# A change to a kernel

A Trainium2 kernel in raw Bass. Each change is traced through the code before it is run; then its result is given, and at the end why.

## The inputs

From the reference program:

~~~python
kernel_name = 'mk_gnn_resnorm_d2_gnn_r32_0ab05b'
~~~

The reference program's inputs, by name, type and shape:

~~~text
x: float32 [50000, 128]
src: int32 [50000]
dst: int32 [50000]
L0_gnn_W: float32 [128, 128]
L0_gnn_Wres: float32 [128, 128]
L0_gnn_gamma: float32 [128]
L0_gnn_beta: float32 [128]
L1_gnn_W_enc: float32 [128, 128]
L1_gnn_b_enc: float32 [128]
L1_gnn_msg_W1: float32 [2, 128, 256]
L1_gnn_msg_b1: float32 [2, 128]
L1_gnn_msg_W2: float32 [2, 128, 128]
L1_gnn_msg_b2: float32 [2, 128]
L1_gnn_upd_W: float32 [2, 128, 256]
L1_gnn_upd_b: float32 [2, 128]
L1_gnn_ln_g: float32 [2, 128]
L1_gnn_ln_b: float32 [2, 128]
L1_gnn_W_out: float32 [128, 128]
L1_gnn_b_out: float32 [128]
~~~

## The kernel

This version passes the check below. Parts that the changes do not touch are left out, as marked.

~~~python
from contextlib import ExitStack
import concourse.bass as bass
from concourse import mybir
F32, F16, I32 = mybir.dt.float32, mybir.dt.float16, mybir.dt.int32
ALU, ACT, AX = mybir.AluOpType, mybir.ActivationFunctionType, mybir.AxisListType
P = 128
N, E, D, L = 50000, 50000, 128, 2
J = 4
CH = P * J
NC = -(-N // CH)
NPAD = NC * CH
LAST = (N - (NC - 1) * CH) // J
COLS = NC * J
TP = 392
EFULL = E // TP
EREST = E - EFULL * TP
G = 4
NG = TP // G
TRASH = NPAD
AGG = NPAD + P
EPS = 1e-5
class Mem:
    def semaphore(self, nc, name):
        self.sems.append(nc.alloc_semaphore(self.tag + name))
        return self.sems[-1]
def chunk(table, c):
    return table[bass.ds(c * CH, CH), :].rearrange("(p j) d -> p (j d)", j=J)
# ... lines 28 to 40 left out
def each_group(eng, body):
# ... lines 42 to 44 left out
    with eng.Fori(1, turns - 1) as i:
        for h in range(2):
            body(i * 2 + h, h, i)
    for h in range(2):
        body(NG - 2 + h, h, turns - 1)
def is_first(turn):
    return isinstance(turn, int) and turn == 0
def is_last(c):
    return isinstance(c, int) and c == NC - 1
def parts(c):
# ... lines 55 to 74 stand in the diff
        with nc.Block() as block:
            @block.sync
            def _(sp):
                sp.wait_ge(s_pad, 1)
                for k, v in enumerate((a["src"], a["dst"])):
# ... lines 80 to 93 stand in the diff
                               allow_small_or_imprecise_dtypes=True).then_inc(s_iota, 1)
                nc.gpsimd.iota(m.lane[:], pattern=[[0, 1]], base=TRASH, channel_multiplier=1,
                               allow_small_or_imprecise_dtypes=True).then_inc(s_iota, 1)
                nc.gpsimd.memset(m.ident[:], 1.0).then_inc(s_const, 1)
                nc.gpsimd.memset(m.upper[:], 1.0).then_inc(s_const, 1)
                pool.wait_ge(s_const, 2)
                nc.gpsimd.affine_select(out=m.ident[:], in_=m.ident[:], compare_op=ALU.is_equal, fill=0.0, base=0,
                                        pattern=[[1, P]], channel_multiplier=-1).then_inc(s_const, 1)
                nc.gpsimd.affine_select(out=m.upper[:], in_=m.upper[:], compare_op=ALU.is_gt, fill=0.0, base=0,
                                        pattern=[[1, P]], channel_multiplier=-1).then_inc(s_const, 1)
            @block.vector
            def _(dve):
                links = [0]
                def link(ins):
                    links[0] += 1
# ... lines 109 to 168 stand in the diff
        sb = lambda n, s, d: ctx.enter_context(nc.sbuf_tensor(m.tag + n, s, d))
        nat = sb("nat", [P, 9, P], F32)
        wt = sb("wt", [P, 9, P], F32)
# ... lines 172 to 175 left out
        ps_t = ctx.enter_context(nc.psum_tensor(m.tag + "ps_t", [P, 3, 512], F32))
        ps_w = ctx.enter_context(nc.psum_tensor(m.tag + "ps_w", [P, 5, 512], F32))
        s_w, s_t, s_c, s_m, s_k = sem("s_w"), sem("s_t"), sem("s_c"), sem("s_m"), sem("s_k")
# ... lines 179 to 192 left out
        with nc.Block() as block:
            @block.sync
            def _(sp):
                for to, what in loads:
                    sp.dma_start(to, what).then_inc(s_w, 16)
                sp.wait_ge(s_w, 16 * len(loads))
            @block.tensor
            def _(pe):
                pe.wait_ge(s_w, 16 * len(loads))
                for k in range(9):
                    last = nc.tensor.transpose(ps_t[:, k // 4, (k % 4) * P:(k % 4 + 1) * P], nat[:, k, :], m.ident[:])
                last.then_inc(s_t, 1)
                pe.wait_ge(s_c, 1)
                p3 = lambda l: wt[:, 4 * l:4 * l + 3, :].rearrange("p k d -> p (k d)")
                nc.tensor.matmul(ps_w[:, 0, 0:384], wenc[:], p3(0), start=True, stop=True)
                nc.tensor.matmul(ps_w[:, 1, 0:384], spread[:, 0, :], p3(0), start=True, stop=True)
                nc.tensor.matmul(ps_w[:, 2, 0:384], spread[:, 1, :], p3(1), start=True, stop=True)
                nc.tensor.matmul(ps_w[:, 3, 0:128], spread[:, 2, :], wt[:, 8, :], start=True, stop=True)
                for l in range(L):
                    nc.tensor.matmul(ps_w[:, 4, l * 256:l * 256 + 128], w2[:, l, :], wt[:, 4 * l + 3, :], start=True, stop=True)
                    last = nc.tensor.matmul(ps_w[:, 4, l * 256 + 128:l * 256 + 256], spread[:, 3 + l, :], wt[:, 4 * l + 3, :],
                                            start=True, stop=True)
                last.then_inc(s_m, 1)
            @block.vector
            def _(dve):
# ... lines 218 to 222 left out
                for k in range(9):
                    at = ps_t[:, k // 4, (k % 4) * P:(k % 4 + 1) * P]
                    if k % 4 == 2:
                        last = nc.vector.tensor_tensor(wt[:, k, :], at, m.ident[:], ALU.add)
                    else:
                        last = nc.vector.tensor_copy(wt[:, k, :], at)
# ... lines 229 to 235 left out
                for l in range(L):
# ... lines 237 to 240 left out
                    last = nc.vector.tensor_tensor(m.bu[:, l, :], ps_w[:, 1 + l, 256:384], rows[:, 2 * l + 1, :], ALU.add)
# ... lines 242 to 245 left out
def scale_stage(nc, m, x):
    R = 4
    with ExitStack() as ctx:
        sem = lambda n: m.semaphore(nc, n)
        sb = lambda n, s, d: ctx.enter_context(nc.sbuf_tensor(m.tag + n, s, d))
# ... lines 251 to 253 left out
        with nc.Block() as block:
            @block.sync
            def _(sp):
                def load(c, b, turn):
                    if not is_first(turn):
                        sp.wait_ge(s_h, c + (1 - R))
                    sp.dma_start(xin[0:parts(c), b, :], chunk_rows(x, c)).then_inc(s_x[b], 16)
                each_chunk(sp, R, load)
            @block.scalar
            def _(act):
                def store(c, b, turn):
                    act.wait_ge(s_h, c + 1)
                    act.dma_start(chunk(m.table_h, c), h[:, b, :]).then_inc(s_out[b], 16)
                each_chunk(act, R, store)
                for b in range(R):
                    act.wait_ge(s_out[b], 16 * slot_uses(R, b))
            @block.vector
            def _(dve):
                def scale(c, b, turn):
                    k = parts(c)
                    dve.wait_ge(s_x[b], turn * 16 + 16)
                    if not is_first(turn):
                        dve.wait_ge(s_out[b], turn * 16)
                    rows = lambda t: t[0:k, b, :].rearrange("p (j d) -> p j d", j=J)
                    nc.vector.tensor_tensor(rows(h), rows(xin),
# ... lines 279 to 285 stand in the diff
        sb = lambda n, s, d: ctx.enter_context(nc.sbuf_tensor(m.tag + n, s, d))
        pb = lambda n, s, d: ctx.enter_context(nc.psum_tensor(m.tag + n, s, d))
        U = 2 * G
        rows = sb("rows", [P, K, U, D], F32)
        gidx = sb("gidx", [P, K, U], I32)
        sidx = sb("sidx", [P, U], I32)
        dcol = sb("dcol", [P, U], F32)
        same = sb("same", [P, U, P], F32)
        later = sb("later", [P, U, P], F32)
        count = sb("count", [P, U], F32)
        keep = sb("keep", [P, U], F32)
        total = sb("total", [P, U, D], F32)
        ps_d = pb("ps_d", [P, 2, G * P], F32)
        ps_m = pb("ps_m", [P, 2, G * P], F32)
        s_row = [[sem(f"s_row{k}_{u}") for u in range(U)] for k in range(K)]
# ... lines 301 to 308 stand in the diff
                    u = h * G + j
                    nc.gpsimd.indirect_dma_start(
                        out=rows[:, k, u, :], out_offset=None, in_=tables[k][:, :],
                        in_offset=bass.IndirectOffsetOnAxis(ap=gidx[:, k, u:u + 1], axis=0)).then_inc(s_row[k][u], 16)
                pool.wait_ge(s_gidx, 1)
                for j in range(G):
                    for k in range(K):
                        gather(k, 0, j)
                def group(g, h, turn):
                    more = not (isinstance(g, int) and g == NG - 1)
# ... lines 319 to 342 left out
            def _(dve):
# ... lines 344 to 350 left out
                def group(g, h, turn):
# ... lines 352 to 357 left out
                    for j in range(G):
                        u = h * G + j
                        last = nc.vector.tensor_scalar(same[:, u, :], ps_d[:, h, j * P:(j + 1) * P], dcol[:, u:u + 1], None,
# ... lines 361 to 365 left out
                    if first_layer:
# ... lines 367 to 380 left out
                        nc.vector.tensor_scalar(sidx[:, now], count[:, now], m.lane[:], None, ALU.add).then_inc(s_keep, 1)
                        dve.wait_ge(s_keep, g * 4 + 4)
                        nc.vector.tensor_copy(m.target[:, bass.ds(g * G, G)], sidx[:, now]).then_inc(s_sidx, 1)
                    else:
                        nc.vector.tensor_copy(sidx[:, now], m.target[:, bass.ds(g * G, G)]).then_inc(s_sidx, 1)
                    if not (isinstance(g, int) and g == NG - 1):
                        if not (isinstance(g, int) and g == 0):
                            dve.wait_ge(s_same, g * G)
                        give_dcol(g + 1, 1 - h)
                    for j in range(G):
                        u = h * G + j
                        for k in range(K):
                            dve.wait_ge(s_row[k][u], turn * 16 + 16)
                        if K == 2:
# ... lines 395 to 401 stand in the diff
                    if K == 2:
                        for j in range(G):
                            u = h * G + j
                            act.wait_ge(s_sum, g * G + (j + 1))
                            nc.scalar.activation(rows[:, 0, u, :], rows[:, 0, u, :], ACT.Relu).then_inc(s_msg, 1)
                    act.wait_ge(s_merged, g + 1)
                    for j in range(G):
                        u = h * G + j
                        if not is_first(turn):
# ... lines 411 to 416 stand in the diff
                    pe.wait_ge(s_dcol, g + 1)
                    if not (isinstance(g, int) and g < 2):
                        pe.wait_ge(s_same, g * G - G)
                    for j in range(G):
                        u = h * G + j
# ... lines 422 to 428 stand in the diff
                        pe.wait_ge(s_total, g * G - G)
                    for j in range(G):
                        u = h * G + j
                        pe.wait_ge(s_same, g * G + (j + 1))
                        if K == 2:
                            pe.wait_ge(s_msg, g * G + (j + 1))
                        else:
                            pe.wait_ge(s_row[0][u], turn * 16 + 16)
# ... lines 437 to 442 stand in the diff
    end = (NC - 1 + min(lags)) // 2
    def straight(steps_from, steps_to):
        for s in range(steps_from, steps_to):
            for body, lag in steps:
                if 0 <= s - lag < NC:
                    body(s - lag, (s - lag) % 2, (s - lag) // 2)
    straight(0, 2 * first)
    with eng.Fori(first, end) as i:
        for b in range(2):
            for body, lag in steps:
                body(i * 2 + (b - lag), (b - lag) % 2, i + (b - lag) // 2)
    straight(2 * end, NC + max(lags))
def conv_stage(nc, m, x):
    with ExitStack() as ctx:
        sem = lambda n: m.semaphore(nc, n)
        sb = lambda n: ctx.enter_context(nc.sbuf_tensor(m.tag + n, [P, 2, CH], F32))
        pb = lambda n: ctx.enter_context(nc.psum_tensor(m.tag + n, [P, 2, CH], F32))
        sum_a, sum_b, xin, agg, agg_t, x_t, relu_t, g_t = (sb(n) for n in ("sum_a", "sum_b", "xin", "agg", "agg_t", "x_t", "relu_t", "g_t"))
        ps_a, ps_x, ps_g, ps_r = (pb(n) for n in ("ps_a", "ps_x", "ps_g", "ps_r"))
        s_sa, s_sb, s_x, s_store = ([sem(f"{n}{b}") for b in range(2)] for n in ("s_sa", "s_sb", "s_x", "s_store"))
        s_pair, s_agg, s_flip_a, s_flip_x, s_agg_t, s_x_t = (sem(n) for n in ("s_pair", "s_agg", "s_flip_a", "s_flip_x", "s_agg_t", "s_x_t"))
        s_conv, s_res, s_relu, s_g, s_stat, s_pad = (sem(n) for n in ("s_conv", "s_res", "s_relu", "s_g", "s_stat", "s_pad"))
        rows = lambda t: t.rearrange("p (j d) -> p j d", j=J)
        with nc.Block() as block:
            @block.sync
            def _(sp):
                sp.wait_ge(s_pad, 1)
                def load(c, b, turn):
                    if not is_first(turn):
                        sp.wait_ge(s_agg, c - 1)
                    sp.dma_start(sum_a[:, b, :], chunk(m.sums[0], c)).then_inc(s_sa[b], 16)
                    sp.dma_start(sum_b[:, b, :], chunk(m.sums[1], c)).then_inc(s_sb[b], 16)
                    if not is_first(turn):
                        sp.wait_ge(s_flip_x, c - 1)
                    sp.dma_start(xin[0:parts(c), b, :], chunk_rows(x, c)).then_inc(s_x[b], 16)
# ... lines 478 to 484 stand in the diff
            def _(pool):
                def pair(c, b, turn):
                    pool.wait_ge(s_sa[b], turn * 16 + 16)
                    pool.wait_ge(s_sb[b], turn * 16 + 16)
                    nc.gpsimd.tensor_tensor(sum_a[:, b, :], sum_a[:, b, :], sum_b[:, b, :], ALU.add).then_inc(s_pair, 1)
                pipelined(pool, [(pair, 0)])
            @block.vector
            def _(dve):
                nc.vector.memset(xin[:], 0.0).then_inc(s_pad, 1)
                def scale(c, b, turn):
# ... lines 495 to 499 left out
                def copy_x(c, b, turn):
# ... lines 501 to 504 left out
                def add(c, b, turn):
                    dve.wait_ge(s_res, c + 1)
                    dve.wait_ge(s_relu, c + 1)
                    if not is_first(turn):
                        dve.wait_ge(s_store[b], turn * 16)
                        dve.wait_ge(s_stat, c - 1)
                    nc.vector.scalar_tensor_tensor(out=g_t[:, b, :], in0=ps_r[:, b, :], scalar=0.0, in1=relu_t[:, b, :],
                                                   op0=ALU.max, op1=ALU.add).then_inc(s_g, 1)
                def stats(c, b, turn):
                    dve.wait_ge(s_g, c + 1)
                    if is_last(c):
                        for j in range(J):
                            last = nc.vector.bn_stats(m.stats[:, c + j, :], g_t[:, b, j * P:j * P + LAST])
# ... lines 518 to 524 stand in the diff
                    act.wait_ge(s_flip_a, c + 1)
                    if not is_first(turn):
                        act.wait_ge(s_conv, c - 1)
                    nc.scalar.copy(agg_t[:, b, :], ps_a[:, b, :]).then_inc(s_agg_t, 1)
                def relu(c, b, turn):
                    act.wait_ge(s_conv, c + 1)
                    if not is_first(turn):
                        act.wait_ge(s_g, c - 1)
                    nc.scalar.activation(relu_t[:, b, :], ps_g[:, b, :], ACT.Relu).then_inc(s_relu, 1)
                pipelined(act, [(copy_agg, 0), (relu, 1)])
            @block.tensor
            def _(pe):
                def flip(c, b, turn):
                    pe.wait_ge(s_x[b], turn * 16 + 16)
                    if not is_first(turn):
                        pe.wait_ge(s_x_t, c - 1)
                    for j in range(J):
                        last = nc.tensor.transpose(ps_x[:, b, j * P:(j + 1) * P], xin[:, b, j * P:(j + 1) * P], m.ident[:])
                    last.then_inc(s_flip_x, 1)
                    pe.wait_ge(s_agg, c + 1)
                    if not is_first(turn):
                        pe.wait_ge(s_agg_t, c - 1)
                    for j in range(J):
                        last = nc.tensor.transpose(ps_a[:, b, j * P:(j + 1) * P], agg[:, b, j * P:(j + 1) * P], m.ident[:])
                    last.then_inc(s_flip_a, 1)
                def products(c, b, turn):
                    pe.wait_ge(s_x_t, c + 1)
                    if not is_first(turn):
                        pe.wait_ge(s_g, c - 1)
                    nc.tensor.matmul(ps_r[:, b, :], m.wres[:], x_t[:, b, :], start=True, stop=True).then_inc(s_res, 1)
                    pe.wait_ge(s_agg_t, c + 1)
                    if not is_first(turn):
                        pe.wait_ge(s_relu, c - 1)
                    nc.tensor.matmul(ps_g[:, b, :], m.w0[:], agg_t[:, b, :], start=True, stop=True).then_inc(s_conv, 1)
                pipelined(pe, [(flip, 0), (products, 1)])
def node_stage(nc, m, x, out, layer):
    conv, final = layer < 0, layer == L - 1
    nxt = layer + 1
    with ExitStack() as ctx:
        sem = lambda n: m.semaphore(nc, n)
        sems = lambda n: [sem(f"{n}{b}") for b in range(2)]
        sb = lambda n: ctx.enter_context(nc.sbuf_tensor(m.tag + n, [P, 2, CH], F32))
        small = lambda n, k: ctx.enter_context(nc.sbuf_tensor(m.tag + n, [P, 2, J, k], F32))
        in_a, in_b, in_c = sb("in_a"), sb("in_b"), sb("in_c")
        y, z, z_t, flat_t = sb("y"), sb("z"), sb("z_t"), sb("flat_t")
        p_out, q_out, b_out, extra = sb("p_out"), sb("q_out"), sb("b_out"), sb("extra")
        v, res = sb("v"), sb("res")
        st, mv, rstd = small("st", 6), small("mv", 2), small("rstd", 1)
        st2, mv2, rstd2 = small("st2", 6), small("mv2", 2), small("rstd2", 1)
# ... lines 574 to 577 left out
        s_store = {k: sems(f"s_store_{k}") for k in "xpqb"}
# ... lines 579 to 585 left out
        with nc.Block() as block:
            @block.sync
            def _(sp):
                if conv:
                    sp.wait_ge(s_pad, 1)
                def load(c, b, turn):
                    again = not is_first(turn)
                    if conv:
                        if again:
                            sp.wait_ge(s_lift, c - 1)
                        sp.dma_start(in_a[:, b, :], m.table_g[bass.ds(c * P, P), :]).then_inc(s_a[b], 16)
                        if again:
                            sp.wait_ge(s_y, c - 1)
                        sp.dma_start(in_b[0:parts(c), b, :], chunk_rows(x, c)).then_inc(s_b[b], 16)
                    else:
                        if again:
                            sp.wait_ge(s_flip, c - 1)
                        sp.dma_start(in_a[:, b, :], chunk(m.sums[2 * nxt], c)).then_inc(s_a[b], 16)
                        sp.dma_start(in_b[:, b, :], chunk(m.sums[2 * nxt + 1], c)).then_inc(s_b[b], 16)
# ... lines 605 to 614 stand in the diff
                        sp.dma_start(chunk_rows(out, c), res[0:parts(c), b, :]).then_inc(s_store["b"][b], 16)
                        return
                    if conv:
                        sp.wait_ge(s_norm, c * J + J)
                        sp.dma_start(chunk(m.table_x1, c), z[:, b, :]).then_inc(s_store["x"][b], 16)
                    sp.wait_ge(s_out_p, c * 2 + 2)
# ... lines 621 to 627 stand in the diff
            @block.gpsimd
            def _(pool):
                def pair(c, b, turn):
                    pool.wait_ge(s_a[b], turn * 16 + 16)
                    pool.wait_ge(s_b[b], turn * 16 + 16)
                    nc.gpsimd.tensor_tensor(in_a[:, b, :], in_a[:, b, :], in_b[:, b, :], ALU.add).then_inc(s_pair, 1)
                def add_extra(c, b, turn):
                    if final:
                        pool.wait_ge(s_store["x"][b], turn * 16 + 16)
                        nc.gpsimd.tensor_tensor(rows(extra[:, b, :]), rows(extra[:, b, :]), over_j(m.bout[:]), ALU.add).then_inc(s_extra, 1)
                        return
                    if not is_first(turn):
                        pool.wait_ge(s_out_b, c * 2 - 2)
                    nc.gpsimd.tensor_tensor(rows(extra[:, b, :]), over_j(m.ub2[:, nxt, :]),
                                            m.deg[:, 1, bass.ds(c * J, J)].unsqueeze(2).to_broadcast([P, J, D]), ALU.mult).then_inc(s_extra_m, 1)
                    pool.wait_ge(s_extra_m, c + 1)
                    nc.gpsimd.tensor_tensor(rows(extra[:, b, :]), rows(extra[:, b, :]), over_j(m.bu[:, nxt, :]), ALU.add).then_inc(s_extra, 1)
                def store_q(c, b, turn):
# ... lines 646 to 652 stand in the diff
                        pool.wait_ge(s_store["q"][b], 16 * slot_uses(2, b))
            @block.scalar
            def _(act):
                if conv:
                    act.wait_ge(s_coef, 1)
                    nc.scalar.activation(coef[:, 2:3], coef[:, 1:2], ACT.Sqrt, bias=m.eps[:]).then_inc(s_coef, 1)
                    act.wait_ge(s_coef, 6)
                def head(c, b, turn):
                    again = not is_first(turn)
# ... lines 662 to 672 left out
                def root(mv, rstd, s_aggr, s_std):
                    def body(c, b, turn):
                        act.wait_ge(s_aggr, c * J + J)
                        nc.scalar.activation(rstd[:, b, :, :], mv[:, b, :, 1:2], ACT.Sqrt, bias=m.eps[:]).then_inc(s_std, 1)
                    return body
                def copy_z(c, b, turn):
                    act.wait_ge(s_flip_z, c + 1)
                    if not is_first(turn):
                        act.wait_ge(s_proj_q if final else s_proj, c - 1 if final else c * 2 - 2)
                    nc.scalar.copy(z_t[:, b, :], ps_t[:, 0, :]).then_inc(s_z_t, 1)
                def evacuate_q(c, b, turn):
                    act.wait_ge(s_proj_q, c + 1)
# ... lines 685 to 692 stand in the diff
                    again = not is_first(turn)
                    pe.wait_ge(s_lift if conv else s_pair, c + 1)
                    if again:
                        pe.wait_ge(s_y if conv else s_sum_t, c - 1)
                    what = flat_t if conv else in_a
                    for j in range(J):
                        last = nc.tensor.transpose(ps_in[:, b, j * P:(j + 1) * P], what[:, b, j * P:(j + 1) * P], m.ident[:])
                    last.then_inc(s_flip, 1)
                def update(c, b, turn):
# ... lines 702 to 704 left out
                    for j in range(J):
                        last = nc.tensor.matmul(ps_u[:, 0, j * D:(j + 1) * D], flat_t[:, b, j * P:(j + 1) * P], m.uw[:, layer, :],
                                                start=True, stop=True)
                    last.then_inc(s_upd, 1)
                def flip_z(c, b, turn):
# ... lines 710 to 712 left out
                    for j in range(J):
                        last = nc.tensor.transpose(ps_t[:, 0, j * P:(j + 1) * P], z[:, b, j * P:(j + 1) * P], m.ident[:])
                    last.then_inc(s_flip_z, 1)
                def project(c, b, turn):
                    pe.wait_ge(s_z_t, c + 1)
                    if not is_first(turn):
                        pe.wait_ge(s_v if final else s_out_q, c - 1)
                    for j in range(J):
                        w = m.wout[:] if final else m.wproj[:, nxt, D:2 * D]
                        last = nc.tensor.matmul(ps_q[:, b, j * D:(j + 1) * D], z_t[:, b, j * P:(j + 1) * P], w, start=True, stop=True)
                    last.then_inc(s_proj_q, 1)
                    if final:
                        return
                    for h in range(2):
                        if not (isinstance(c, int) and c == 0):
                            pe.wait_ge(s_out_b, c * 2 + (h - 1))
                        for k in range(2):
                            j = 2 * h + k
                            last = nc.tensor.matmul(ps_pb[:, h, k * 2 * D:(k + 1) * 2 * D], z_t[:, b, j * P:(j + 1) * P],
# ... lines 732 to 738 stand in the diff
                    links = [0]
                    def link(ins):
                        links[0] += 1
                        ins.then_inc(s_coef, 1)
                        dve.wait_ge(s_coef, links[0])
                    nc.vector.memset(in_b[:], 0.0).then_inc(s_pad, 1)
                    link(nc.vector.bn_aggr(coef[:, 0:2], m.stats[:].rearrange("p c s -> p (c s)")))
# ... lines 746 to 751 left out
                def make_y(c, b, turn):
# ... lines 753 to 776 left out
                def measure_y(c, b, turn):
                    measure(y, st, mv, s_y, s_stat, s_aggr, c, b)
                def norm_y(c, b, turn):
# ... lines 780 to 785 left out
                def evacuate(c, b, turn):
                    for h in range(2):
# ... lines 788 to 795 left out
                        nc.vector.tensor_tensor(rows(p_out[:, b, :])[:, two, :], both[:, :, 0, :],
                                                m.bp[:, nxt, :].unsqueeze(1).to_broadcast([P, 2, D]), ALU.add).then_inc(s_out_p, 1)
                        nc.vector.tensor_tensor(rows(b_out[:, b, :])[:, two, :], both[:, :, 1, :],
                                                rows(extra[:, b, :])[:, two, :], ALU.add).then_inc(s_out_b, 1)
                def make_v(c, b, turn):
                    dve.wait_ge(s_proj_q, c + 1)
                    dve.wait_ge(s_extra, c + 1)
                    nc.vector.tensor_tensor(v[:, b, :], ps_q[:, b, :], extra[:, b, :], ALU.add).then_inc(s_v, 1)
                def measure_v(c, b, turn):
                    measure(v, st2, mv2, s_v, s_stat2, s_aggr2, c, b)
                def norm_v(c, b, turn):
                    def free():
# ... lines 808 to 815 stand in the diff
    m.table_h, m.table_x1 = table("table_h", NPAD, D), table("table_x1", NPAD, D)
    m.table_g = table("table_g", NC * P, CH)
    m.table_p, m.table_q, m.table_b = ([table(f"table_{k}{l}", NPAD, D) for l in range(L)] for k in "pqb")
    m.sums = [table(f"sums{k}", AGG, D) for k in range(2 * (L + 1))]
    with ExitStack() as ctx:
        sb = lambda n, s, d=F32: ctx.enter_context(nc.sbuf_tensor(n, s, d))
        m.edge, m.gather = sb("edge", [P, 2, TP], I32), sb("gather", [P, 2, TP], I32)
        m.target, m.dstf = sb("target", [P, TP], I32), sb("dstf", [P, TP])
        m.deg, m.norm = sb("deg", [P, 2, COLS]), sb("norm", [P, 2, COLS])
        m.ident, m.upper, m.lane, m.eps = sb("ident", [P, P]), sb("upper", [P, P]), sb("lane", [P, 1]), sb("eps", [P, 1])
# ... lines 826 to 831 stand in the diff
            make(nc, m, *args)
            nc.clear_and_free_semaphores(m.sems)
            nc.all_engine_barrier()
# ... lines 835 to 845 stand in the diff
    import concourse.bacc as bacc
    from concourse.bass_utils import run_bass_kernel_spmd as run
    nc = bacc.Bacc("TRN2", target_bir_lowering=False, num_devices=1)
# ... lines 849 to 853 left out
    out = nc.dram_tensor("out_0", (N, D), F32, kind="ExternalOutput").ap()
    build(nc, a, out)
    return run(nc, [arrays], core_ids=[0]).results[0]["out_0"]
~~~

## The check

Each version is built for the chip and then run in the instruction-level simulator with its race detector on. The run must end, and the outputs must be finite and agree with the reference within bounds. A version can fail by a data race, a semaphore race, a deadlock, NaN or inf, wrong values, a read of memory that it has not written, or a refusal by the build. The simulator fills memory that was never written with NaN and refuses most reads of bytes that still belong to an earlier tile. The race detector takes semaphore waits and drains, with what follows from them, as order. Queue order serves between TensorE's matmuls and transposes, except in the row-tile case below; on another engine it does not order a compute instruction's write after an earlier compute instruction's read, whatever the distance. It also counts as data races, when nothing orders them, two engines on one PSUM bank and 32-partition quadrant, reads included; two matmuls from different row tiles of one tiling mode into one bank and quadrant; and two Pool instructions in which different Q7 cores both read or both write the same 16 partitions, the cores being counted from each operand's start partition. A wait on an engine's compute instruction covers its earlier compute instructions. Most reads of SBUF or PSUM bytes last written under another tensor's name are refused, padding included.

## Change 1, to the kernel above

~~~diff
--- before.py
+++ after.py
@@ -55,20 +55,33 @@
     return LAST if is_last(c) else P
 def slot_uses(ring, b):
     return len(range(b, NC, ring))
+def zero_tables(m, eng, tables, done):
+    dmas = 0
+    for table in tables:
+        flat = table.rearrange("n d -> (n d)")
+        for at in range(0, AGG * D, P * 2048):
+            k = min(P * 2048, AGG * D - at)
+            eng.dma_start(flat[at:at + k].rearrange("(p f) -> p f", p=P), m.zeros[:, 0:k // P]).then_inc(done, 16)
+            dmas += 1
+    eng.wait_ge(done, 16 * dmas)
+def one_hot(nc, m, k, tile, low, high):
+    nc.vector.tensor_scalar(low, m.iota[:, 0:P], m.bins[:, 2 * k, bass.ds(tile, 1)], None, ALU.is_equal)
+    return nc.vector.tensor_scalar(high, m.iota[:], m.bins[:, 2 * k + 1, bass.ds(tile, 1)], None, ALU.is_equal)
+def finish_degrees(nc, m, dve, k, ps_hist, s_root):
+    nc.vector.tensor_copy(m.deg[:, k, :], ps_hist[:, 0:COLS])
+    nc.vector.tensor_scalar(m.norm[:, k, :], ps_hist[:, 0:COLS], 1.0, None, ALU.max).then_inc(s_root, 1)
+    dve.wait_ge(s_root, 2)
+    nc.vector.reciprocal(m.norm[:, k, :], m.norm[:, k, :])
 def setup_stage(nc, m, a):
     with ExitStack() as ctx:
         sem = lambda n: m.semaphore(nc, n)
         sb = lambda n, s, d: ctx.enter_context(nc.sbuf_tensor(m.tag + n, s, d))
         pb = lambda n, s, d: ctx.enter_context(nc.psum_tensor(m.tag + n, s, d))
         iota_f = sb("iota_f", [P, COLS], F32)
-        iota_h = sb("iota_h", [P, COLS], F16)
         ints = sb("ints", [P, 4, TP], I32)
-        bins = sb("bins", [P, 4, TP], F32)
         low = sb("low", [P, 2, 8, P], F16)
         high = sb("high", [P, 2, 8, COLS], F16)
-        zero_h = sb("zero_h", [P, COLS], F16)
-        zeros = sb("zeros", [P, 2048], F32)
-        ps_hist = pb("ps_hist", [P, 2, 512], F32)
+        ps_hist = pb("ps_hist", [P, 512], F32)
         s_pad, s_edges, s_iota, s_const = sem("s_pad"), sem("s_edges"), sem("s_iota"), sem("s_const")
         s_zero, s_zeroed = sem("s_zero"), sem("s_zeroed")
         s_chain, s_hot, s_counted, s_root = sem("s_chain"), sem("s_hot"), sem("s_counted"), sem("s_root")
@@ -80,14 +93,7 @@
                     sp.dma_start(m.edge[0:EFULL, k, :], v[0:EFULL * TP].rearrange("(p t) -> p t", t=TP)).then_inc(s_edges, 16)
                     sp.dma_start(m.edge[EFULL:P, k, 0:EREST], v[EFULL * TP:E].rearrange("(p t) -> p t", p=1)).then_inc(s_edges, 16)
                 sp.wait_ge(s_zero, 1)
-                dmas = 0
-                for table in m.sums:
-                    flat = table.rearrange("n d -> (n d)")
-                    for at in range(0, AGG * D, P * 2048):
-                        k = min(P * 2048, AGG * D - at)
-                        sp.dma_start(flat[at:at + k].rearrange("(p f) -> p f", p=P), zeros[:, 0:k // P]).then_inc(s_zeroed, 16)
-                        dmas += 1
-                sp.wait_ge(s_zeroed, 16 * dmas)
+                zero_tables(m, sp, m.sums[0:2], s_zeroed)
             @block.gpsimd
             def _(pool):
                 nc.gpsimd.iota(iota_f[:], pattern=[[1, COLS]], base=0, channel_multiplier=0,
@@ -109,60 +115,56 @@
                     ins.then_inc(s_chain, 1)
                     dve.wait_ge(s_chain, links[0])
                 nc.vector.memset(m.edge[:], -1).then_inc(s_pad, 1)
-                nc.vector.memset(zeros[:], 0.0).then_inc(s_zero, 1)
+                nc.vector.memset(m.zeros[:], 0.0).then_inc(s_zero, 1)
                 nc.vector.memset(m.eps[:], EPS)
-                link(nc.vector.memset(zero_h[:], 0.0))
+                link(nc.vector.memset(m.zero_h[:], 0.0))
                 dve.wait_ge(s_edges, 64)
                 for k in range(2):
                     v = m.edge[:, k, :]
                     nc.vector.tensor_scalar(m.gather[:, k, :], v, 0, None, ALU.max)
                     link(nc.vector.tensor_scalar(ints[:, 0, :], v, 2, 127, ALU.arith_shift_right, ALU.bitwise_and))
-                    link(nc.vector.tensor_copy(bins[:, 2 * k, :], ints[:, 0, :]))
+                    link(nc.vector.tensor_copy(m.bins[:, 2 * k, :], ints[:, 0, :]))
                     link(nc.vector.tensor_scalar(ints[:, 1, :], v, 9, 2, ALU.arith_shift_right, ALU.arith_shift_left))
                     link(nc.vector.tensor_scalar(ints[:, 2, :], v, 3, None, ALU.bitwise_and))
                     link(nc.vector.tensor_tensor(ints[:, 3, :], ints[:, 1, :], ints[:, 2, :], ALU.add))
-                    link(nc.vector.tensor_copy(bins[:, 2 * k + 1, :], ints[:, 3, :]))
+                    link(nc.vector.tensor_copy(m.bins[:, 2 * k + 1, :], ints[:, 3, :]))
                 link(nc.vector.tensor_copy(m.dstf[:], m.edge[:, 1, :]))
                 dve.wait_ge(s_iota, 2)
-                link(nc.vector.tensor_copy(iota_h[:], iota_f[:]))
+                link(nc.vector.tensor_copy(m.iota[:], iota_f[:]))
                 def one_hots(i, first):
-                    for k in range(2):
+                    for h in range(2):
                         if not first:
-                            dve.wait_ge(s_counted, i * 2 + (k - 1))
+                            dve.wait_ge(s_counted, i * 2 + (h - 1))
                         for u in range(8):
-                            nc.vector.tensor_scalar(low[:, k, u, :], iota_h[:, 0:P], bins[:, 2 * k, bass.ds(i * 8 + u, 1)],
-                                                    None, ALU.is_equal)
-                            last = nc.vector.tensor_scalar(high[:, k, u, :], iota_h[:], bins[:, 2 * k + 1, bass.ds(i * 8 + u, 1)],
-                                                           None, ALU.is_equal)
+                            last = one_hot(nc, m, 0, i * 16 + (8 * h + u), low[:, h, u, :], high[:, h, u, :])
                         last.then_inc(s_hot, 1)
                 one_hots(0, True)
-                with dve.Fori(1, TP // 8) as i:
+                with dve.Fori(1, TP // 16) as i:
                     one_hots(i, False)
-                dve.wait_ge(s_counted, 2 * (TP // 8) + 1)
-                for k in range(2):
-                    nc.vector.tensor_copy(m.deg[:, k, :], ps_hist[:, k, 0:COLS])
-                    last = nc.vector.tensor_scalar(m.norm[:, k, :], ps_hist[:, k, 0:COLS], 1.0, None, ALU.max)
-                last.then_inc(s_root, 1)
-                dve.wait_ge(s_root, 2)
-                nc.vector.reciprocal(m.norm[:], m.norm[:])
+                dve.wait_ge(s_counted, TP // 8 - 2)
+                for u in range(8):
+                    last = one_hot(nc, m, 0, TP - 8 + u, low[:, 0, u, :], high[:, 0, u, :])
+                last.then_inc(s_hot, 1)
+                dve.wait_ge(s_counted, TP // 8 + 1)
+                finish_degrees(nc, m, dve, 0, ps_hist, s_root)
             @block.scalar
             def _(act):
                 act.wait_ge(s_root, 1)
-                nc.scalar.activation(m.norm[:], m.norm[:], ACT.Sqrt).then_inc(s_root, 1)
+                nc.scalar.activation(m.norm[:, 0, :], m.norm[:, 0, :], ACT.Sqrt).then_inc(s_root, 1)
             @block.tensor
             def _(pe):
                 pe.wait_ge(s_chain, 1)
-                for k in range(2):
-                    nc.tensor.matmul(ps_hist[:, k, 0:COLS], zero_h[:, 0:P], zero_h[:], start=True, stop=False)
-                with pe.Fori(0, TP // 8) as i:
-                    for k in range(2):
-                        pe.wait_ge(s_hot, i * 2 + (k + 1))
-                        for u in range(8):
-                            last = nc.tensor.matmul(ps_hist[:, k, 0:COLS], low[:, k, u, :], high[:, k, u, :], start=False, stop=False)
-                        last.then_inc(s_counted, 1)
-                for k in range(2):
-                    last = nc.tensor.matmul(ps_hist[:, k, 0:COLS], zero_h[:, 0:P], zero_h[:], start=False, stop=True)
-                last.then_inc(s_counted, 1)
+                nc.tensor.matmul(ps_hist[:, 0:COLS], m.zero_h[:, 0:P], m.zero_h[:], start=True, stop=False)
+                def count(turn, h):
+                    pe.wait_ge(s_hot, turn + 1)
+                    for u in range(8):
+                        last = nc.tensor.matmul(ps_hist[:, 0:COLS], low[:, h, u, :], high[:, h, u, :], start=False, stop=False)
+                    last.then_inc(s_counted, 1)
+                with pe.Fori(0, TP // 16) as i:
+                    for h in range(2):
+                        count(i * 2 + h, h)
+                count(TP // 8 - 1, 0)
+                nc.tensor.matmul(ps_hist[:, 0:COLS], m.zero_h[:, 0:P], m.zero_h[:], start=False, stop=True).then_inc(s_counted, 1)
 def weight_stage(nc, m, a):
     with ExitStack() as ctx:
         sem = lambda n: m.semaphore(nc, n)
@@ -279,7 +281,7 @@
                                             m.norm[0:k, 0, bass.ds(c * J, J)].unsqueeze(2).to_broadcast([k, J, D]),
                                             ALU.mult).then_inc(s_h, 1)
                 each_chunk(dve, R, scale)
-def edge_stage(nc, m, tables, sums, first_layer):
+def edge_stage(nc, m, tables, sums, later_sums, first_layer):
     K = len(tables)
     with ExitStack() as ctx:
         sem = lambda n: m.semaphore(nc, n)
@@ -301,8 +303,15 @@
         s_add = [sem("s_add_even"), sem("s_add_odd")]
         s_gidx, s_sidx, s_dcol, s_drow, s_same = sem("s_gidx"), sem("s_sidx"), sem("s_dcol"), sem("s_drow"), sem("s_same")
         s_sum, s_msg, s_merged, s_total, s_go = sem("s_sum"), sem("s_msg"), sem("s_merged"), sem("s_total"), sem("s_go")
-        s_count, s_keep, s_masked = sem("s_count"), sem("s_keep"), sem("s_masked")
+        s_count, s_keep = sem("s_count"), sem("s_keep")
+        low, high = sb("low", [P, U, P], F16), sb("high", [P, U, COLS], F16)
+        ps_hist = pb("ps_hist", [P, 512], F32)
+        s_hot, s_counted, s_root, s_zeroed = sem("s_hot"), sem("s_counted"), sem("s_root"), sem("s_zeroed")
         with nc.Block() as block:
+            @block.sync
+            def _(sp):
+                if first_layer:
+                    zero_tables(m, sp, later_sums, s_zeroed)
             @block.gpsimd
             def _(pool):
                 def gather(k, h, j):
@@ -395,7 +404,16 @@
                             nc.vector.tensor_tensor(rows[:, 0, u, :], rows[:, 0, u, :], rows[:, 1, u, :], ALU.add).then_inc(s_sum, 1)
                     if not one_before_last:
                         give_gidx(g + 2, h)
+                    if first_layer:
+                        if not is_first(turn):
+                            dve.wait_ge(s_counted, g - 1)
+                        for j in range(G):
+                            last = one_hot(nc, m, 1, g * G + j, low[:, h * G + j, :], high[:, h * G + j, :])
+                        last.then_inc(s_hot, 1)
                 each_group(dve, group)
+                if first_layer:
+                    dve.wait_ge(s_counted, NG + 1)
+                    finish_degrees(nc, m, dve, 1, ps_hist, s_root)
             @block.scalar
             def _(act):
                 def group(g, h, turn):
@@ -411,6 +429,9 @@
                             act.wait_ge(s_add[j % 2], g * 32 + (16 * (j // 2) - 48))
                         nc.scalar.copy(total[:, u, :], ps_m[:, h, j * P:(j + 1) * P]).then_inc(s_total, 1)
                 each_group(act, group)
+                if first_layer:
+                    act.wait_ge(s_root, 1)
+                    nc.scalar.activation(m.norm[:, 1, :], m.norm[:, 1, :], ACT.Sqrt).then_inc(s_root, 1)
             @block.tensor
             def _(pe):
                 def spread_targets(g, h):
@@ -422,7 +443,16 @@
                         last = nc.tensor.transpose(ps_d[:, h, j * P:(j + 1) * P], dcol[:, u:u + 1].to_broadcast([P, P]), m.ident[:])
                     last.then_inc(s_drow, 1)
                 spread_targets(0, 0)
+                if first_layer:
+                    nc.tensor.matmul(ps_hist[:, 0:COLS], m.zero_h[:, 0:P], m.zero_h[:], start=True, stop=False)
+                def count(g, h):
+                    pe.wait_ge(s_hot, g + 1)
+                    for u in range(h * G, h * G + G):
+                        last = nc.tensor.matmul(ps_hist[:, 0:COLS], low[:, u, :], high[:, u, :], start=False, stop=False)
+                    last.then_inc(s_counted, 1)
                 def group(g, h, turn):
+                    if first_layer and not (isinstance(g, int) and g == 0):
+                        count(g - 1, 1 - h)
                     if not (isinstance(g, int) and g == NG - 1):
                         spread_targets(g + 1, 1 - h)
                     if not is_first(turn):
@@ -437,6 +467,9 @@
                         last = nc.tensor.matmul(ps_m[:, h, j * P:(j + 1) * P], same[:, u, :], rows[:, 0, u, :], start=True, stop=True)
                     last.then_inc(s_merged, 1)
                 each_group(pe, group)
+                if first_layer:
+                    count(NG - 1, 1)
+                    nc.tensor.matmul(ps_hist[:, 0:COLS], m.zero_h[:, 0:P], m.zero_h[:], start=False, stop=True).then_inc(s_counted, 1)
 def pipelined(eng, steps):
     lags = [lag for _, lag in steps]
     first = (2 + max(lags) + 1) // 2
@@ -478,7 +511,7 @@
                 def store(c, b, turn):
                     sp.wait_ge(s_g, c + 1)
                     sp.dma_start(m.table_g[bass.ds(c * P, P), :], g_t[:, b, :]).then_inc(s_store[b], 16)
-                pipelined(sp, [(load, 0), (store, 2)])
+                pipelined(sp, [(load, 0), (store, 3)])
                 for b in range(2):
                     sp.wait_ge(s_store[b], 16 * slot_uses(2, b))
             @block.gpsimd
@@ -518,7 +551,7 @@
                     else:
                         last = nc.vector.bn_stats(m.stats[:, bass.ds(c, 1), :].rearrange("p o s -> p (o s)"), g_t[:, b, :])
                     last.then_inc(s_stat, 1)
-                pipelined(dve, [(scale, 0), (copy_x, 0), (add, 1), (stats, 1)])
+                pipelined(dve, [(scale, 0), (copy_x, 0), (add, 2), (stats, 2)])
             @block.scalar
             def _(act):
                 def copy_agg(c, b, turn):
@@ -605,10 +638,10 @@
                         if again:
                             sp.wait_ge(s_y, c - 1)
                         sp.dma_start(in_c[:, b, :], chunk(m.table_b[layer], c)).then_inc(s_c[b], 16)
-                        if final:
-                            if again:
-                                sp.wait_ge(s_v, c - 1)
-                            sp.dma_start(extra[:, b, :], chunk(m.table_x1, c)).then_inc(s_store["x"][b], 16)
+                def load_x1(c, b, turn):
+                    if not is_first(turn):
+                        sp.wait_ge(s_v, c - 1)
+                    sp.dma_start(extra[:, b, :], chunk(m.table_x1, c)).then_inc(s_store["x"][b], 16)
                 def store(c, b, turn):
                     if final:
                         sp.wait_ge(s_res, c * J + J)
@@ -621,7 +654,7 @@
                     sp.dma_start(chunk(m.table_p[nxt], c), p_out[:, b, :]).then_inc(s_store["p"][b], 16)
                     sp.wait_ge(s_out_b, c * 2 + 2)
                     sp.dma_start(chunk(m.table_b[nxt], c), b_out[:, b, :]).then_inc(s_store["b"][b], 16)
-                pipelined(sp, [(load, 0), (store, 2)])
+                pipelined(sp, [(load, 0)] + ([(load_x1, 3), (store, 6)] if final else [(store, 5)]))
                 for b in range(2):
                     for k in ("b",) if final else ("x", "p", "b") if conv else ("p", "b"):
                         sp.wait_ge(s_store[k][b], 16 * slot_uses(2, b))
@@ -646,7 +679,7 @@
                     pool.wait_ge(s_out_q, c + 1)
                     pool.sem_inc(s_go, 1)
                     pool.dma_start(chunk(m.table_q[nxt], c), q_out[:, b, :]).then_inc(s_store["q"][b], 16)
-                steps = ([] if conv else [(pair, 0)]) + [(add_extra, 0)] + ([] if final else [(store_q, 2)])
+                steps = ([] if conv else [(pair, 0)]) + [(add_extra, 3)] + ([] if final else [(store_q, 5)])
                 pipelined(pool, steps)
                 if not final:
                     for b in range(2):
@@ -685,8 +718,8 @@
                     if not is_first(turn):
                         act.wait_ge(s_store["q"][b], turn * 16)
                     nc.scalar.copy(q_out[:, b, :], ps_q[:, b, :]).then_inc(s_out_q, 1)
-                pipelined(act, [(head, 0), (copy_z, 1), (root(mv, rstd, s_aggr, s_std), 0)]
-                          + ([(root(mv2, rstd2, s_aggr2, s_std2), 1)] if final else [(evacuate_q, 1)]))
+                pipelined(act, [(head, 0), (copy_z, 3), (root(mv, rstd, s_aggr, s_std), 1)]
+                          + ([(root(mv2, rstd2, s_aggr2, s_std2), 4)] if final else [(evacuate_q, 4)]))
             @block.tensor
             def _(pe):
                 def flip(c, b, turn):
@@ -732,7 +765,7 @@
                                                     m.wproj[:, nxt, :].rearrange("p (k d) -> p k d", k=3)[:, 0:3:2, :],
                                                     start=True, stop=True)
                         last.then_inc(s_proj, 1)
-                pipelined(pe, [(flip, 0), (flip_z, 1)] + ([] if conv else [(update, 0)]) + [(project, 1)])
+                pipelined(pe, [(flip, 1 if conv else 0), (flip_z, 3)] + ([] if conv else [(update, 1)]) + [(project, 4)])
             @block.vector
             def _(dve):
                 if conv:
@@ -808,8 +841,8 @@
                         if not is_first(turn):
                             dve.wait_ge(s_store["b"][b], turn * 16)
                     finish(v, res, mv2, rstd2, s_std2, s_rstd2, s_res, c, b, free)
-                pipelined(dve, [(make_y, 0), (measure_y, 0)] + ([(make_v, 1), (measure_v, 1), (norm_y, 0), (norm_v, 1)] if final
-                                                               else [(evacuate, 1), (norm_y, 0)]))
+                pipelined(dve, [(norm_y, 2), (make_y, 1), (measure_y, 1)] + ([(norm_v, 5), (make_v, 4), (measure_v, 4)] if final
+                                                                     else [(evacuate, 4)]))
 def build(nc, a, out):
     m = Mem()
     table = lambda n, r, w: nc.dram_tensor(n, [r, w], F32, kind="Internal").ap()
@@ -826,6 +859,8 @@
         m.w0, m.wres, m.wproj, m.wout = sb("w0", [P, D]), sb("wres", [P, D]), sb("wproj", [P, L, 3 * D]), sb("wout", [P, D])
         m.uw, m.ub2 = sb("uw", [P, L, D]), sb("ub2", [P, L, D])
         m.bp, m.bq, m.bu, m.bout, m.bn = sb("bp", [P, L, D]), sb("bq", [P, L, D]), sb("bu", [P, L, D]), sb("bout", [P, D]), sb("bn", [P, 2])
+        m.iota, m.zero_h, m.zeros = sb("iota", [P, COLS], F16), sb("zero_h", [P, COLS], F16), sb("zeros", [P, 2048])
+        m.bins = sb("bins", [P, 4, TP])
         m.stats = sb("stats", [P, NC - 1 + J, 6])
         def stage(name, make, *args):
             m.tag, m.sems = name + "_", []
@@ -835,11 +870,11 @@
         stage("setup", setup_stage, a)
         stage("weights", weight_stage, a)
         stage("scale", scale_stage, a["x"])
-        stage("edges", edge_stage, [m.table_h], m.sums[0:2], True)
+        stage("edges", edge_stage, [m.table_h], m.sums[0:2], m.sums[2:], True)
         stage("conv", conv_stage, a["x"])
         stage("nodes", node_stage, a["x"], out, -1)
         for l in range(L):
-            stage(f"edges{l}", edge_stage, [m.table_p[l], m.table_q[l]], m.sums[2 * l + 2:2 * l + 4], False)
+            stage(f"edges{l}", edge_stage, [m.table_p[l], m.table_q[l]], m.sums[2 * l + 2:2 * l + 4], None, False)
             stage(f"nodes{l}", node_stage, a["x"], out, l)
 def kernel(**inputs):
     import numpy as np
~~~

### Trace

1. Hunks in order.
 - Helpers `zero_tables`, `one_hot`, `finish_degrees` are added. Setup keeps one histogram bank and moves `bins`, `iota`, `zero_h`, `zeros` to `m`.
 - Setup sync zeroes `m.sums[0:2]` only.
 - Setup DVE, ACT and PE count k=0 only, in 49 groups of 8 tiles, with `s_hot`, `s_counted`, `s_root`.
 - Edge stage gains `later_sums`, fp16 `low`/`high`, `ps_hist`, four semaphores and a sync block; `s_masked` goes. DVE makes k=1 one-hots, PE counts them, ACT takes the root.
 - Conv: SP store lag 2→3, DVE `add`/`stats` lag 1→2.
 - Node: `load_x1` is split out at lag 3, store goes to lag 5 (6 when final), and Pool, ACT, PE and DVE get new lags and order.
 - Build: four persistent tensors and changed edge arguments.

2. Setup counts. NC=98, COLS=392, TP=392. `Fori(1, 24)` plus the peeled first trip gives 48 groups; group 48 covers tiles 384..391. Group t=2i+h waits `s_counted >= t-1`, which is the count of t-2 in the same slot. Group 48 waits 47 = `TP // 8 - 2`. PE waits `s_hot` up to 49. The closing matmul brings `s_counted` to 50 = `TP // 8 + 1`. `s_root` goes 1 from DVE, 2 from ACT, then the reciprocal runs. All agree.

3. Does anything read norm or degree k=1 too early? `scale_stage` reads `m.norm[0:k, 0, ...]`. The printed reader of `m.deg[:, 1, ...]` is in the node stage, after the first edge stage. The hidden conv `scale` body also runs after that stage. No printed read comes early.

4. Zeroing. AGG*D = 50304*128 = 6438912, or 24 full pieces of 262144 and one of 147456, 1152 elements per partition. `m.zeros` is written in setup. The edge sync block writes `sums[2:]` while that stage accumulates into `sums[0:2]`: disjoint tables. The final wait is the full 16*25*4 = 1600.

5. Edge histogram slots. DVE group g writes slots `h * G + j` after `s_counted >= g-1`, meaning count(g-2) finished. PE `count(g-1, 1-h)` waits `s_hot >= g`. For g=0,1 no wait is due. At g=50 DVE waits 49, which PE group 49 supplies through count(48). At the end `count(97, 1)` gives 98 and the closing matmul 99 = NG+1. The local `def count` is inside the PE function, so DVE's tensor `count` is unharmed.

6. Does the early `count(g-1)` stall PE in a ring? It needs DVE to finish group g-1, including `s_row` for g-1. DVE's own `s_counted` wait there is g-2, supplied by PE group g-2 through count(g-3). The Pool body is partly hidden, but the printed PE order leaves merge g-1 ahead of count(g-1). No printed cycle appears.

7. Edge PSUM. `ps_d` has two banks, `ps_m` two, `ps_hist` one. The Trainium skill's PSUM page says `first_mm` clears only the bank it addresses, so the other groups' starts cannot clear the histogram's bits. Output is 392 fp32 columns, within one bank. DVE reads it after the final count.

8. Conv with DVE add lag 2 and SP store lag 3. At DVE step s, `add(s-2)` needs store(s-4). SP issues that at step s-1, after load(s-1). That load needs scale(s-3) and flip_x(s-3), both reachable. Relu(s-2) is in ACT step s-1, and products(s-2) in PE step s-1. They need add(s-4), done in DVE step s-2. Slot reuse remains guarded by `s_g`, `s_stat`, `s_store`. Closed.

9. `pipelined` bounds in the conv-type node stage. SP lags [0,5]: first=4, end=48, so the loop starts at s=8 and store has c=3. DVE lags [2,1,1,4]: first=3, end=49, with smallest c=2 in the loop. Pool lags [3,5]: end=50, largest c=96. Last-chunk handling stays in Python integers. Indices close.

10. DVE's own rewrites of `y` and `mv` in the new order. `norm_y(c-1)` must consume ACT's root(c-1), which waits `s_aggr` of c-1. DVE issued that after `norm_y(c-2)`. That chain would order the old reads before `make_y(c)` at the same step. The bodies of `norm_y` and `finish` are hidden, but nothing printed contradicts it.

11. Node evacuation rings. `evacuate(c)` runs at DVE step c+4 and `project(c)` at PE step c+4. `project` waits for evacuate(c-1), of DVE step c+3. Stores of `p_out` and `b_out` for c come at SP step c+5, and their reuse is `evacuate(c+2)` at DVE step c+6. Do those outlive the load gates? load(c+5) waits `s_y >= c+4`, met by make_y(c+3) at DVE step c+4. That precedes c+6, so these slots close.

12. The same question for `z` in the `conv` stage (layer -1). SP's store there does `sp.wait_ge(s_norm, c * J + J)` and then `sp.dma_start(chunk(m.table_x1, c), z[:, b, :])` with `s_store["x"][b]`. `z` has two slots, so norm_y(c+2) overwrites what that DMA reads. The write must follow the DMA's completion, otherwise it is a race. SP does not wait for the `x` store before its end-of-stage loop, so an engine upstream of the `z` write has to wait. The exact wait is in the omitted bodies, but the printed buffer and store make it necessary for the race-free version before the change.

13. First trips, by number.
 - DVE step 3: norm_y(1), make_y(2), measure_y(2). `s_y` = 3.
 - DVE step 4: norm_y(2) comes first and reuses z slot 0, so it needs store(0). make_y(3) comes after it.
 - SP steps 0..4: loads 0..4 only. load(4) needs `s_y >= 3`, available.
 - SP step 5: load(5), then store(0). load(5) first meets `sp.wait_ge(s_lift, c - 1)` = 4, and later `sp.wait_ge(s_y, c - 1)` = 4.
 - The fourth `s_y` increment is make_y(3). It stands behind norm_y(2), which stands behind store(0), which stands behind load(5).

14. Can anything break the ring? `s_y` counts one per chunk, as `pe.wait_ge(s_y if conv ...)` and the load's own c-1 show, so make_y(2) cannot supply 4. The in_b wait is unconditional for `again`, and c=5 has turn 2. SP is one sequencer, so store(0) cannot be issued past its pending wait. If the `x` wait stood earlier than norm_y(2) on a producer of that chunk, the ring would only tighten. With the former lags, store(0) followed load(2), which needed just `s_y >= 1`; norm_y(2) at step 2 then had its slot.

15. Remaining places. In layers 0 and 1, `z` is not stored by SP, so this ring is absent there. The final stage's store(c) at SP step c+6 follows load(c+6), which needs make_y(c+4) at DVE step c+5. norm_v(c+2), which needs the store, is at DVE step c+7, so that one closes. load_x1 at lag 3 waits make_v(c-2), of DVE step c+2, which is reachable.

16. Weighing. The histogram split, the table zeroing and the conv pipeline close. The first certain fault is in the first node stage: SP load(5) waits for make_y(3), DVE waits in norm_y(2) for the `x` store of chunk 0, and that store is queued behind load(5). It does not depend on timing. The forecast is a deadlock. The residual doubt is the hidden placement of the `z` slot wait.

Verdict before the run: it deadlocks (chance of passing: 6 in 100).

### Result

The version deadlocked.

~~~text
DeadlockException: Deadlock detected!
simulate(): machine quiescent with 9 timeline(s) still parked — deadlock:
  Core 0: SP waits for DVE, DVE waits for SP.
  The program has branches, so an instruction said to be still to come may never run.
  Core 0: SP is stuck at I-2545 (DMACopy, kernel.py:632): nodes_s_y (Sem121) is 3 and must be >= 4. DVE I-3283 (TensorTensor, kernel.py:792) would add 1, but comes 6 instructions after I-3276, where DVE is stuck; 4 more instructions would add to it.
  Core 0: DVE is stuck at I-3276 (EventSemaphore, just before kernel.py:808): nodes_s_store_x0 (Sem106) is 0 and must be >= 16. SP I-2547 (DMACopy, kernel.py:652) would add 16, but comes 1 instruction after I-2545, where SP is stuck; 5 more instructions would add to it.
  Core 0: PL is stuck at I-2726 (TensorTensor, kernel.py:674): nodes_s_out_b (Sem131) is 0 and must be >= 2. DVE I-3298 (TensorTensor, kernel.py:831) would add 1, but comes 18 instructions after I-3276, where DVE is stuck; 15 more instructions would add to it.
  Core 0: ACT is stuck at I-2859 (Activation, kernel.py:709): nodes_s_aggr (Sem123) is 12 and must be >= 16. DVE I-3291 (BNStatsAggregate, kernel.py:801) would add 1, but comes 12 instructions after I-3276, where DVE is stuck; 19 more instructions would add to it.
  Core 0: PE is stuck at I-3029 (Even
~~~

## Trying a fix

Step 13 already found it: nodes_s_y stays 3 because make_y(3) is behind the DVE wait on nodes_s_store_x0, whose DMA is queued behind SP load(5), needing 4. The repair must issue store(0) before load(5). Store lag 4 for the conv node stage does so.

~~~diff
--- before.py
+++ after.py
@@ -655,5 +655,5 @@
                     sp.wait_ge(s_out_b, c * 2 + 2)
                     sp.dma_start(chunk(m.table_b[nxt], c), b_out[:, b, :]).then_inc(s_store["b"][b], 16)
-                pipelined(sp, [(load, 0)] + ([(load_x1, 3), (store, 6)] if final else [(store, 5)]))
+                pipelined(sp, [(load, 0)] + ([(load_x1, 3), (store, 6)] if final else [(store, 4 if conv else 5)]))
                 for b in range(2):
                     for k in ("b",) if final else ("x", "p", "b") if conv else ("p", "b"):
~~~

Store(c) now follows load(c+4), which needs make_y(c+2) from DVE step c+3. Its x DMA is issued before SP waits for evacuate(c), so norm_y(c+2) can proceed. Load(c+5) then waits for evacuate(c) at DVE step c+4, which needs only loads up to c+4. The loop starts at s=6 with c=2, so indices hold. The main risk is another ring through left-out waits, or in layers 0 and 1. Chance of passing: 80 in 100.

The patched version passed the check.

The pass confirms that store lag 4 breaks the ring. It does not test that hunk alone, and the patched version was not run on a chip. The patch cures the fault. It gives up one load of lead in this stage: load(c+5) now also follows SP's waits for evacuate(c). "The repair must issue store(0) before load(5)" is too strong: by the printed lines, `(make_y, 1)` ahead of `(norm_y, 2)` likely supplies the fourth increment too.

## Why change 1 failed

The rule comes from the code and the message: a ring slot's freeing store must not be queued behind a load whose wait needs work that follows the slot's next use. Before the change, store lag 2 with `norm_y` at lag 0, behind `make_y`, kept these lines clear of it. A chip would hang as well: these are real semaphore waits, and the Trainium skill's hang page lists unsatisfiable waits as a cause.

The trace in hindsight. Step 13 decided it, and the message bears out its counts. Step 12 rested on left-out lines for the `x` slot wait, inferred from the two slots of `z` and its store; the message settles that DVE holds that wait, ahead of the fourth `s_y` increment. The pass of the patched version settles the doubts of steps 6 and 10 for the simulator only.

To carry over. When pipeline lags are changed, check each store that frees a ring slot: the loads that the same engine issues before it must not wait for a step that runs only after that slot is reused.
